# A change to a kernel

A Trainium2 kernel in raw Bass. Each change is traced through the code before it is run; then its result is given, and at the end why.

## The inputs

From the reference program:

~~~python
kernel_name = 'mk_adj_preln_d2_adj_512_28f7ba'
~~~

The reference program's inputs, by name, type and shape:

~~~text
x: float32 [128, 128, 512]
adj: float32 [128, 128]
L0_gnn_b: float32 [128]
L1_gnn_Wq: float32 [512, 512]
L1_gnn_bq: float32 [512]
L1_gnn_Wk: float32 [512, 512]
L1_gnn_bk: float32 [512]
L1_gnn_Wv: float32 [512, 512]
L1_gnn_bv: float32 [512]
~~~

## The kernel

This version passes the check below. Parts that the changes do not touch are left out, as marked.

~~~python
from contextlib import ExitStack
import numpy as np
import concourse.bass as bass
from concourse import mybir
ALU = mybir.AluOpType
ACT = mybir.ActivationFunctionType
F32 = mybir.dt.float32
F16 = mybir.dt.float16
U32 = mybir.dt.uint32
AX = mybir.AxisListType
P = 128
H, HD = 8, 64
GROUP = 4
RING = 8
X_RING, Y_RING = 10, 4
# ... lines 16 to 20 left out
UP_BITS = float((2 * 127 + 14) << 23)
PEAK_FLOOR = 2.0 ** -32
LOAD_AHEAD, MOMENTS_AHEAD, NORM_AHEAD, TURN_AHEAD, PREP_AHEAD = 7, 6, 5, 5, 2
# ... lines 24 to 30 stand in the diff
    KC = D // P
    VW = HD + 1
    VP = HD + 2
    with ExitStack() as ctx:
        def sb(name, shape, dt=F32):
            return ctx.enter_context(nc.sbuf_tensor(name, shape, dt))
        def ps(name, shape, dt=F32):
            return ctx.enter_context(nc.psum_tensor(name, shape, dt))
        def sem(name):
            return ctx.enter_context(nc.semaphore(name))
        ident = sb("ident", [P, P])
        ident16 = sb("ident16", [P, P], F16)
        adj_sb = sb("adj_sb", [P, P])
        mask8 = sb("mask8", [P, P])
# ... lines 45 to 52 stand in the diff
        pow2 = sb("pow2", [P, 4])
        up = sb("up", [P, 4])
        down = sb("down", [P, 4])
# ... lines 56 to 59 left out
        bqk_peak = sb("bqk_peak", [P, 2])
        w_peak = sb("w_peak", [P, 4])
        q_peaks = sb("q_peaks", [P, KC])
        bqk_up = sb("bqk_up", [P, 2, KC])
# ... lines 64 to 75 left out
        h32 = sb("h32", [P, 2, D])
        h16 = sb("h16", [P, 4, 2, D], F16)
        hT = sb("hT", [P, HT_GROUPS, 2, KC, GROUP, P], F16)
# ... lines 79 to 85 left out
        shifted = sb("shifted", [P, H, P])
        probs = sb("probs", [P, H, P])
        probs16 = sb("probs16", [P, 2, 2, H, P], F16)
        probsT = sb("probsT", [P, 2, 2, H, P], F16)
        scaled_sum = sb("scaled_sum", [P, 2, H // 2])
        out_scale = sb("out_scale", [P, 2, 2, H // 2])
        proj = ps("proj", [P, 4, 512])
        O_HIGH, AV_BANK = 2, 3
        sc = ps("sc", [P, 4, 512])
        QK_BANKS = (1, 0)
# ... lines 96 to 108 stand in the diff
        peak_done, peak_rows_ready, peak_all_done, scale_step, scale_done = (
            sem("peak_done"), sem("peak_rows_ready"), sem("peak_all_done"), sem("scale_step"), sem("scale_done"))
        floor_done, q_peaks_done = sem("floor_done"), sem("q_peaks_done")
        w_peak_done, down_done, undo_done, redo_done, bias_done, score_scale_done = (
            sem("w_peak_done"), sem("down_done"), sem("undo_done"), sem("redo_done"), sem("bias_done"), sem("score_scale_done"))
        mask_done, adjT_ready, heads_done, rests_done = sem("mask_done"), sem("adjT_ready"), sem("heads_done"), sem("rests_done")
        bn_done, mv_done, norm_step, norm_done = sem("bn_done"), sem("mv_done"), sem("norm_step"), sem("norm_done")
        h32_done, h_head_done, h_rest_done = sem("h32_done"), sem("h_head_done"), sem("h_rest_done")
        turned, ident16_done = sem("turned"), sem("ident16_done")
        hT_first = [sem(f"hT_first{i}") for i in range(GROUP)]
        hT_done = [sem(f"hT_done{i}") for i in range(GROUP)]
        a_ready, a_evac = sem("a_ready"), sem("a_evac")
        qk_ready, qk_evac, qk_head_done, qk_rest_done = sem("qk_ready"), sem("qk_evac"), sem("qk_head_done"), sem("qk_rest_done")
        v_ready, v_head_done, v_evac = sem("v_ready"), sem("v_head_done"), sem("v_evac")
        s_ready, masked_done, max_done, shifted_done, probs_done = (
            sem("s_ready"), sem("masked_done"), sem("max_done"), sem("shifted_done"), sem("probs_done"))
        probs_head_done, probs_rest_done = sem("probs_head_done"), sem("probs_rest_done")
        probsT_done = [sem(f"probsT_done{i}") for i in range(2)]
        o_ready, sum_done, out_scale_done, y_done = sem("o_ready"), sem("sum_done"), sem("out_scale_done"), sem("y_done")
        y_low_done, y_scaled, y_summed = sem("y_low_done"), sem("y_scaled"), sem("y_summed")
        probs_turned, last_probsT_done, last_o_ready = sem("probs_turned"), sem("last_probsT_done"), sem("last_o_ready")
        c_done, xc_done, x1_done = sem("c_done"), sem("xc_done"), sem("x1_done")
        def wait(eng, s, count):
            if not isinstance(count, int) or count > 0:
                eng.wait_ge(s, count)
        def in_range(base, k):
            return not isinstance(base, int) or 0 <= base + k < B
# ... lines 136 to 142 stand in the diff
                eng.wait_ge(hT_first[k], 1)
            else:
                eng.wait_ge(hT_done[k % GROUP], 4 * (k - k % GROUP))
        def adjacency_bank(m):
            return FIRST_BANKS[m] if m < len(FIRST_BANKS) else proj[:, AV_BANK, :]
        def v_bank(m):
            return proj[:, QK_BANKS[1] if m >= B - V_BEHIND and m % 2 else AV_BANK, :]
        def last_heads(half):
            return slice(H // 2 * half, H // 2 * half + H // 2)
        def probs_bank(half):
            return proj[:, AV_BANK if half == 0 else QK_BANKS[1], :].bitcast(F16)
# ... lines 154 to 161 left out
        def _(sp):
            def load(base, k):
                if in_range(base, k):
                    wait(sp, xc_done, base + k - X_RING + 1)
                    sp.dma_start(x_in[:, k % X_RING, :], x[base + k, :, :]).then_inc(x_loaded[k % X_RING], 16)
            def store(base, k):
                if in_range(base, k):
                    sp.wait_ge(y_done, base + k + 1)
                    sp.dma_start(out[base + k, :, :], y[:, (base + k) % Y_RING, :]).then_inc(y_stored[(base + k) % Y_RING], 16)
            load(0, 0)
            sp.dma_start(adj_sb[:, :], adj).then_inc(adj_loaded, 16)
            for k in range(1, GROUP):
                load(0, k)
            for c in range(KC):
                sp.dma_start(w_raw[:, 0, c, :], wq[c * P:(c + 1) * P, :]).then_inc(q_loaded[c], 16)
            sp.dma_start(w_raw[:, 1, :, :], wk.rearrange("(c p) n -> p c n", p=P)).then_inc(w_loaded[1], 16)
# ... lines 178 to 183 stand in the diff
                if in_range(base, k):
                    m = base + k
                    sp.wait_ge(h_rest_done, m + 1)
                    wait(sp, qk_ready, 2 * (m - m % GROUP - (HT_GROUPS - 1) * GROUP))
                    wait(sp, v_ready, m + 1 - HT_GROUPS * GROUP)
                    sp.dma_start_transpose(
                        group_T(k),
                        h16[:, k % 4, :, :].rearrange("p s n -> p (s n)")).then_inc(hT_done[k % GROUP], 16)
            def transpose_probs(base, k):
                if in_range(base, k):
                    sp.wait_ge(probs_rest_done, base + k + 1)
                    wait(sp, o_ready, base + k - 1)
                    sp.dma_start_transpose(probsT[:, k % 2, :, :, :].rearrange("p s h n -> p (s h) n"),
                                           probs16[:, k % 2, :, :, :].rearrange("p s h n -> p (s h n)")).then_inc(probsT_done[k % 2], 16)
# ... lines 198 to 207 left out
            def store_summed(i):
                m = BY_SCALAR[i]
# ... lines 210 to 216 stand in the diff
            transpose_probs(B, -4)
            store_summed(0)
            transpose_probs(B, -3)
# ... lines 220 to 227 stand in the diff
        def _(pool):
            pool.memset(ident[:, :], 0.0).then_inc(ident_step, 1)
# ... lines 230 to 235 left out
            pool.affine_select(out=ident[:, :], in_=ident[:, :], compare_op=ALU.not_equal, fill=1.0, base=0,
                               pattern=[[-1, P]], channel_multiplier=1).then_inc(ident_step, 1)
            pool.wait_ge(pool_const, 4)
            def norm_scales(base, k):
                if in_range(base, k):
                    r = k % 2
                    m = base + k
                    pool.wait_ge(mv_done, m + 1)
                    pool.tensor_tensor(var_eps[:, r, :], mean_var[:, r, 1:2], eps[:, :], ALU.add).then_inc(norm_step, 1)
                    pool.wait_ge(norm_step, 3 * m + 1)
                    pool.tensor_tensor(inv_std[:, r, :], var_eps[:, r, :], minus_half[:, :],
                                       ALU.pow).then_inc(norm_step, 1)
                    pool.wait_ge(norm_step, 3 * m + 2)
                    wait(pool, h_head_done, m - 1)
                    wait(pool, h32_done, m - 1)
                    pool.tensor_tensor(h_mul[:, r, :], inv_std[:, r, :].to_broadcast([P, 2]), plus_minus[:, :],
                                       ALU.mult).then_inc(norm_step, 1)
                    pool.wait_ge(norm_step, 3 * m + 3)
                    pool.tensor_tensor(h_add[:, r, :], mean_var[:, r, 0:1], h_mul[:, r, 1:2],
                                       ALU.mult).then_inc(norm_done, 1)
            def rest(base, k):
                if in_range(base, k):
                    pool.wait_ge(h32_done, base + k + 1)
                    pool.wait_ge(h_head_done, base + k + 1)
                    if in_range(base, k - 4):
                        pool.wait_ge(a_ready, base + k - 3)
                        wait_transposed(pool, base + k - 4)
                    pool.tensor_tensor(h16[:, k % 4, 1, :], h32[:, k % 2, :], h16[:, k % 4, 0, :],
                                       ALU.subtract).then_inc(h_rest_done, 1)
            def add_bv(base, k):
                if in_range(base, k):
                    m = base + k
                    pool.wait_ge(xc_done, m + 1)
                    pool.tensor_tensor(x1[:, k % RING, :], x1[:, k % RING, :], bv_rows[:, :], ALU.add).then_inc(x1_done, 1)
            def qk_rest(base, k, u):
                if in_range(base, k):
                    count = 2 * (base + k) + u % 2 + 1
                    pool.wait_ge(qk_evac, count)
                    pool.wait_ge(qk_head_done, count)
                    pool.tensor_tensor(qk_place(k, u, 1), qk32[:, u % 2, :], qk_place(k, u, 0),
                                       ALU.subtract).then_inc(qk_rest_done, 1)
            def probs_rest(base, k):
                if in_range(base, k):
                    pool.wait_ge(probs_head_done, base + k + 1)
# ... lines 280 to 293 stand in the diff
                qk_rest(base, k, u)
                if k == 0:
                    rest(base, 4)
                elif k == 1:
                    norm_scales(base, 7)
                else:
                    rest(base, k + NORM_AHEAD)
                qk_rest(base, k, u + 1)
                if k == 0:
                    rest(base, 5)
# ... lines 304 to 324 left out
            def add_x1(i):
                m = BY_SCALAR[i]
                pool.wait_ge(x1_done, m + 1)
                pool.wait_ge(y_scaled, i + 1)
                pool.tensor_tensor(y[:, m % Y_RING, :], y[:, m % Y_RING, :], x1[:, m % RING, :], ALU.add).then_inc(y_summed, 1)
            def last_rest(half):
# ... lines 331 to 337 stand in the diff
            add_x1(0)
            probs_rest(B, -3)
            add_x1(1)
# ... lines 341 to 347 stand in the diff
                if in_range(base, k):
                    m = base + k
                    act.wait_ge(norm_done, m + 1)
                    wait(act, h_rest_done, m - 1)
# ... lines 352 to 354 left out
                    args = dict(scale=h_mul[:, k % 2, 0:1], bias=h_add[:, k % 2, :])
                    nc.scalar.activation(h32[:, k % 2, :], x_in[:, k % X_RING, :], ACT.Relu, **args).then_inc(h32_done, 1)
                    nc.scalar.activation(h16[:, k % 4, 0, :], x_in[:, k % X_RING, :], ACT.Relu, **args).then_inc(h_head_done, 1)
            def qk_out(base, k, u):
                if in_range(base, k):
                    count = 2 * (base + k) + u % 2 + 1
# ... lines 361 to 364 left out
                    bias = bqk_up[:, u // KC, u % KC:u % KC + 1]
# ... lines 366 to 375 left out
            def exps(base, k):
                if in_range(base, k):
# ... lines 378 to 380 left out
                    nc.scalar.activation(probs16[:, k % 2, 0, :, :], shifted[:, :, :], ACT.Exp, scale=HD ** -0.5).then_inc(probs_head_done, 1)
                    wait(act, probs_rest_done, m)
                    nc.scalar.activation(probs[:, :, :], shifted[:, :, :], ACT.Exp, scale=HD ** -0.5).then_inc(probs_done, 1)
            def c_of(base, k):
                if in_range(base, k):
                    m = base + k
                    if isinstance(base, int) and m == 0:
# ... lines 388 to 394 stand in the diff
                    act.wait_ge(c_done, m + 1)
                    wait(act, y_done, m - RING + 1)
                    nc.scalar.activation(x1[:, k % RING, :], x_in[:, k % X_RING, :], ACT.Identity, bias=c_col[:, k % RING, :]).then_inc(xc_done, 1)
            def w_head(j, batch):
# ... lines 399 to 408 stand in the diff
            nc.scalar.activation(adjT[:, 0, :], proj[:, AV_BANK, 0:P], ACT.Identity, scale=up[:, 3:4]).then_inc(heads_done, 1)
            def turn_out(k):
                act.wait_ge(turned, k + 1)
                nc.scalar.activation(group_T(k), TURN_BANKS[k].bitcast(F16).rearrange("p (c n) -> p c n", n=P),
# ... lines 413 to 425 stand in the diff
                elif k == 1:
                    w_head(1, 2)
# ... lines 428 to 447 left out
            for k in range(ATTN_BEHIND, B):
                slot(0, k)
            v_head(B, -V_OUT_BEHIND)
            def scaled_out(i):
                m = BY_SCALAR[i]
                act.wait_ge(out_scale_done, m + 1)
                wait(act, y_stored[m % Y_RING], 16 * (m // Y_RING))
                for h in range(H):
                    last = nc.scalar.activation(y[:, m % Y_RING, h * HD:h * HD + HD], o_view(m)[:, h % 2, h // 2, 0:HD],
                                                ACT.Identity, scale=out_scale[:, m % 2, h % 2, h // 2:h // 2 + 1])
                last.then_inc(y_scaled, 1)
            def last_exps(half):
                heads = last_heads(half)
# ... lines 461 to 468 stand in the diff
                nc.scalar.activation(probsT[:, 1, :, last_heads(half), :],
                                     probs_bank(half).rearrange("p (s h n) -> p s h n", s=2, n=P), ACT.Copy).then_inc(last_probsT_done, 1)
# ... lines 471 to 475 left out
            scaled_out(0)
            exps(B, -3)
            v_head(B, -2)
            scaled_out(1)
# ... lines 480 to 489 stand in the diff
                if in_range(base, k):
                    m = base + k
                    dve.wait_ge(x_loaded[k % X_RING], 16 * (m // X_RING) + 16)
                    nc.vector.bn_stats(stats[:, k % 2, :], x_in[:, k % X_RING, :]).then_inc(bn_done, 1)
# ... lines 494 to 500 left out
            def adjacency_out(base, k):
                if in_range(base, k):
# ... lines 503 to 505 left out
                    rows = adjacency_bank(m)
# ... lines 507 to 531 left out
            def out_scale_of(m, count):
                if m >= B - 4:
                    dve.wait_ge(y_scaled, m - B + 5)
                dve.wait_ge(o_ready, m + 1)
                nc.vector.tensor_scalar(scaled_sum[:, :, :], o_view(m)[:, :, :, HD], redo[:, 2:3], None,
                                        ALU.mult).then_inc(sum_done, 1)
                dve.wait_ge(sum_done, count)
                nc.vector.reciprocal(out_scale[:, m % 2, :, :], scaled_sum[:, :, :]).then_inc(out_scale_done, 1)
            def attention_out(base, k, count=None):
                if in_range(base, k):
                    m = base + k
                    out_scale_of(m, count or m + 1)
                    dve.wait_ge(out_scale_done, count or m + 1)
                    dve.wait_ge(x1_done, m + 1)
                    wait(dve, y_stored[m % Y_RING], 16 * (m // Y_RING))
                    for h in HEAD_ORDER:
                        cols = slice(h * HD, h * HD + HD)
                        last = nc.vector.scalar_tensor_tensor(y[:, m % Y_RING, cols], o_view(m)[:, h % 2, h // 2, 0:HD],
                                                              out_scale[:, m % 2, h % 2, h // 2:h // 2 + 1],
                                                              x1[:, m % RING, cols], ALU.mult, ALU.add)
                        if h == H - 2:
                            last.then_inc(y_low_done, 1)
                    last.then_inc(y_done, 1)
            def last_softmax(half):
                heads = last_heads(half)
                wait(dve, shifted_done, B - 1)
                dve.wait_ge(s_ready, B)
                nc.vector.scalar_tensor_tensor(masked[:, heads, :], score_banks(B - 1)[:, half, :].rearrange("p (h n) -> p h n", n=P),
                                               score_scale[:, :], mask8[:, :].unsqueeze(1).to_broadcast([P, H // 2, P]),
                                               ALU.mult, ALU.add).then_inc(masked_done, 1)
                dve.wait_ge(masked_done, B + half)
                nc.vector.tensor_reduce(row_max[:, heads], masked[:, heads, :], AX.X, ALU.max).then_inc(max_done, 1)
                dve.wait_ge(max_done, B + half)
# ... lines 565 to 570 stand in the diff
                nc.vector.tensor_scalar(scaled_sum[:, half, :], o_view(m)[:, half, :, HD], redo[:, 2:3], None,
                                        ALU.mult).then_inc(sum_done, 1)
                dve.wait_ge(sum_done, count)
                nc.vector.reciprocal(out_scale[:, m % 2, half, :], scaled_sum[:, half, :]).then_inc(out_scale_done, 1)
                dve.wait_ge(out_scale_done, count)
                dve.wait_ge(x1_done, B)
                dve.wait_ge(y_stored[m % Y_RING], 16 * (m // Y_RING))
                for i in range(H // 2):
                    cols = slice((2 * i + half) * HD, (2 * i + half) * HD + HD)
                    last = nc.vector.scalar_tensor_tensor(y[:, m % Y_RING, cols], o_view(m)[:, half, i, 0:HD],
                                                          out_scale[:, m % 2, half, i:i + 1],
                                                          x1[:, m % RING, cols], ALU.mult, ALU.add)
                if half == 1:
                    last.then_inc(y_done, 1)
            def moments(k):
                stats_of(0, k)
                moments_wait(0, k)
                moments_of(0, k)
# ... lines 589 to 598 left out
            def scales_of(i):
# ... lines 600 to 606 left out
                nc.vector.tensor_scalar(up[:, c].bitcast(U32), pow2[:, c].bitcast(U32), -1.0, UP_BITS,
                                        ALU.mult, ALU.add).then_inc(scale_done, 1)
                nc.vector.tensor_scalar(down[:, c], pow2[:, c], 1.0 / (W_SCALE * H_SCALE), None, ALU.mult).then_inc(down_done, 1)
            def projection_scales(j, i):
                dve.wait_ge(down_done, i + 1)
                nc.vector.tensor_scalar(undo[:, j:j + 1], down[:, j:j + 1], 1.0 / P_SCALE, None, ALU.mult).then_inc(undo_done, 1)
                dve.wait_ge(scale_done, i + 1)
                nc.vector.tensor_scalar(redo[:, j:j + 1], up[:, j:j + 1], H_SCALE * P_SCALE, None, ALU.mult).then_inc(redo_done, 1)
                if j < 2:
                    dve.wait_ge(redo_done, i)
                    nc.vector.tensor_scalar(bqk_up[:, j, :], bqk[:, j, :], redo[:, j:j + 1], None, ALU.mult).then_inc(bias_done, 1)
            def w_rest(j, i, parts=range(KC)):
                for c in parts:
# ... lines 620 to 629 stand in the diff
                                        apply_absolute_value=True).then_inc(q_peaks_done, 1)
            nc.vector.memset(v16[:, 0, :, :, HD:VW].rearrange("p g h e -> p (g h) e"), 1.0).then_inc(mask_done, 1)
            dve.wait_ge(ident_step, 2)
            nc.vector.tensor_copy(ident16[:, :], ident[:, :]).then_inc(ident16_done, 1)
            moments(0)
            dve.wait_ge(adj_loaded, 16)
            dve.wait_ge(floor_done, 1)
            peak_of(3, adj_sb[:, :])
# ... lines 638 to 658 stand in the diff
            dve.wait_ge(q_peaks_done, KC)
            dve.wait_ge(floor_done, 2)
            peak_of(0, q_peaks[:, :])
            floored(0, 2)
            def turn_out(k):
                dve.wait_ge(turned, k + 1)
# ... lines 665 to 675 stand in the diff
            w_peak_of(1, 3)
            adjacency_out(0, 1)
            nc.vector.tensor_scalar(mask8[:, :], adj_sb[:, :], 0.0, -8e9, ALU.is_equal, ALU.mult).then_inc(mask_done, 1)
            moments(6)
            moments(7)
            scales_of(2)
            projection_scales(1, 2)
            w_rest(1, 2)
            dve.wait_ge(undo_done, 2)
            nc.vector.tensor_tensor(score_scale[:, :], undo[:, 0:1], undo[:, 1:2], ALU.mult).then_inc(score_scale_done, 1)
            dve.wait_ge(score_scale_done, 1)
            dve.wait_ge(mask_done, 2)
            def slot(base, k):
# ... lines 689 to 696 left out
                if k > 1:
                    stats_of(base, k + MOMENTS_AHEAD)
                    moments_wait(base, k + MOMENTS_AHEAD)
                    moments_of(base, k + MOMENTS_AHEAD)
                attention_out(base, k - Y_BEHIND)
            for k in range(B):
# ... lines 703 to 705 left out
                if k == 2:
                    w_peak_of(2, 4)
# ... lines 708 to 713 stand in the diff
            for k in range(-5, -1):
                softmax_masked(B, k)
                softmax_shift(B, k)
                v_rest(B, k)
                if k == -4 or k == -3:
                    out_scale_of(B + k - 2, B + k - 1)
            last_softmax(0)
            out_scale_of(B - 4, B - 3)
# ... lines 722 to 729 stand in the diff
            PAIRS = ((0, 0), (0, 1), (1, 0))
            def adjacency(base, k):
                if in_range(base, k):
                    pe.wait_ge(h_rest_done, base + k + 1)
# ... lines 734 to 739 stand in the diff
                    last.then_inc(a_ready, 1)
            def qk_chunk(base, k, u):
                if in_range(base, k):
                    if u == 0:
                        for i in range(GROUP):
                            wait_transposed(pe, base + k + i)
                    wait(pe, qk_evac, 2 * (base + k) - 1 + u % 2)
                    if u % 2 == 0:
# ... lines 748 to 754 stand in the diff
                                                    hT[:, k // GROUP % HT_GROUPS, t, c, :, :].rearrange("p g n -> p (g n)"),
                                                    start=(c == 0 and i == 0), stop=(c == KC - 1 and i == 2))
                    last.then_inc(qk_ready, 1)
            def v_rows(base, k):
                if in_range(base, k):
# ... lines 760 to 765 left out
                    pe.wait_ge(a_evac, min(m + V_BEHIND + PREP_AHEAD + 1, B))
                    for c in range(KC):
                        if base + k == 0:
                            pe.wait_ge(rests_done, 2 + 2 * KC + c)
                        for i, (s, t) in enumerate(PAIRS):
                            last = nc.tensor.matmul(v_bank(m), hT[:, m // GROUP % HT_GROUPS, s, c, k % GROUP, :],
                                                    w16[:, 2, t, c, :], start=(c == 0 and i == 0),
                                                    stop=(c == KC - 1 and i == 2))
                    last.then_inc(v_ready, 1)
            def scores(base, k):
                if in_range(base, k):
                    m = base + k
# ... lines 778 to 784 stand in the diff
                                rows = slice(half * HD, half * HD + HD)
                                last = nc.tensor.matmul(score_banks(m)[:, half, c * P:(c + 1) * P],
                                                        qkT[rows, k // GROUP % 2, s, 0, c, k % GROUP, :],
                                                        qkT[rows, k // GROUP % 2, t, 1, c, k % GROUP, :],
                                                        start=(i == 0), stop=(i == 2))
                    last.then_inc(s_ready, 1)
            def probs_times_v(base, k):
                if in_range(base, k):
                    m = base + k
# ... lines 794 to 799 stand in the diff
                        pe.wait_ge(masked_done, B - 1)
                    elif m == B - 2:
                        pe.wait_ge(y_done, B - 5)
                    else:
                        pe.wait_ge(y_scaled, 1 if m == B - 5 else 2)
                    for h in range(H):
                        for i, (s, t) in enumerate(PAIRS):
                            w = HD if t else VW
                            last = nc.tensor.matmul(o_view(m)[:, h % 2, h // 2, 0:w], probsT[:, k % 2, s, h % 2 * 4 + h // 2, :],
                                                    v16[:, t, k % GROUP, h, 0:w],
                                                    start=(i == 0), stop=(i == 2))
                    last.then_inc(o_ready, 1)
            def peak_to_rows(i):
                c = MATRICES[i]
                pe.wait_ge(peak_done, i + 1)
                nc.tensor.matmul(peak_rows[:, i, :], peak[:, c:c + 1].to_broadcast([P, P]), ident[:, :],
                                 start=True, stop=True).then_inc(peak_rows_ready, 1)
            pe.wait_ge(ident_step, 2)
# ... lines 818 to 823 stand in the diff
                    last = nc.tensor.transpose(TURN_BANKS[k].bitcast(F16)[:, i * P:(i + 1) * P],
                                               h16[:, k, i // KC, i % KC * P:(i % KC + 1) * P], ident16[:, :])
# ... lines 826 to 850 stand in the diff
                slot(0, k)
            def turn_last_probs(half):
                pe.wait_ge(probs_rest_done, B + half)
                pe.wait_ge(v_evac, B - 1 + half)
                for i in range(H):
                    last = nc.tensor.transpose(probs_bank(half)[:, i * P:(i + 1) * P],
                                               probs16[:, 1, i // 4, H // 2 * half + i % 4, :], ident16[:, :])
                last.then_inc(probs_turned, 1)
            def last_probs_times_v(half):
                pe.wait_ge(last_probsT_done, half + 1)
                pe.wait_ge(v_evac, B)
                pe.wait_ge(masked_done, B + half)
                for c in range(H // 2):
                    for i, (s, t) in enumerate(PAIRS):
                        w = HD if t else VW
                        last = nc.tensor.matmul(o_last[:, half, c, 0:w], probsT[:, 1, s, H // 2 * half + c, :],
# ... lines 867 to 901 left out
~~~

## The check

Each version is built for the chip and then run in the instruction-level simulator with its race detector on. The run must end, and the outputs must be finite and agree with the reference within bounds. A version can fail by a data race, a semaphore race, a deadlock, NaN or inf, wrong values, a read of memory that it has not written, or a refusal by the build. The simulator fills memory that was never written with NaN and refuses most reads of bytes that still belong to an earlier tile.

## Change 1, to the kernel above

~~~diff
--- before.py
+++ after.py
@@ -24,7 +24,7 @@
 ATTN_BEHIND, OUT_BEHIND, STORE_BEHIND = 5, 6, 7
 V_BEHIND, V_OUT_BEHIND, Y_BEHIND, BV_BEHIND = 5, 6, 6, 4
 HT_GROUPS = 3
-DVE_RESTS = 2
+FIRST_PART = 2
 def graph_layers(nc, x, adj, b0, wq, bq, wk, bk, wv, bv, out):
     B, N, D = x.shape
     assert N == P and D == H * HD and B % (2 * GROUP) == 0 and ATTN_BEHIND % 2 == 1
@@ -45,8 +45,8 @@
         adjT = sb("adjT", [P, 2, P], F16)
         w_raw = sb("w_raw", [P, 3, KC, D])
         w16 = sb("w16", [P, 3, 2, KC, D], F16)
-        bqk = sb("bqk", [P, 2, KC])
-        b0_col = sb("b0_col", [P, 1])
+        bias_rows = sb("bias_rows", [2 * KC + 1, P])
+        bias_cols = sb("bias_cols", [P, 2 * KC + 1])
         bv_rows = sb("bv_rows", [P, D])
         peak = sb("peak", [P, 4])
         peak_all = sb("peak_all", [P, 4])
@@ -96,13 +96,15 @@
         o_low = proj[:, 1:O_HIGH + 1, 0:H // 2 * VW].rearrange("p t (h e) -> p t h e", e=VW)
         o_late = sc[:, 0:2, 0:H // 2 * VW].rearrange("p t (h e) -> p t h e", e=VW)
         o_last = sc[:, 2:4, 0:H // 2 * VW].rearrange("p t (h e) -> p t h e", e=VW)
-        FIRST_BANKS = (proj[:, AV_BANK, :], sc[:, 0, :], sc[:, 1, :], sc[:, 2, :], sc[:, 3, :], proj[:, AV_BANK, :], sc[:, 0, :])
-        FIRST_FREE = (0, 0, 0, 0, 0, 1, 2)
+        FIRST_BANKS = (proj[:, AV_BANK, :], sc[:, 0, :], sc[:, 1, :], sc[:, 2, :], sc[:, 3, :], proj[:, AV_BANK, :], proj[:, O_HIGH, :])
+        FIRST_FREE = (0, 0, 0, 0, 0, 1, 0)
         TURN_BANKS = (proj[:, 0, :], proj[:, 1, :], sc[:, 3, :], sc[:, 1, :])
+        BIAS_BANK = sc[:, 2, 0:2 * KC + 1]
         peak_rows = proj[:, O_HIGH, :].rearrange("p (i n) -> p i n", n=P)
         x_loaded = [sem(f"x_loaded{i}") for i in range(X_RING)]
         y_stored = [sem(f"y_stored{i}") for i in range(Y_RING)]
-        adj_loaded, bias_loaded, bqk_loaded = sem("adj_loaded"), sem("bias_loaded"), sem("bqk_loaded")
+        adj_loaded, bv_loaded, bias_loaded = sem("adj_loaded"), sem("bv_loaded"), sem("bias_loaded")
+        bias_turned, bias_cols_done = sem("bias_turned"), sem("bias_cols_done")
         w_loaded = [sem(f"w_loaded{j}") for j in range(3)]
         q_loaded = [sem(f"q_loaded{c}") for c in range(KC)]
         ident_step, pool_const = sem("ident_step"), sem("pool_const")
@@ -136,7 +138,9 @@
         def qk_place(k, u, part):
             return qkT[:, k // GROUP % 2, part, u // KC, u % KC, :, :].rearrange("p g n -> p (g n)")
         MATRICES = (3, 0, 1, 2)
-        BY_SCALAR = (B - 6, B - 5, B - 4)
+        BY_SCALAR = (B - 6, B - 5, B - 4, B - 2)
+        bqk = bias_cols[:, 0:2 * KC].rearrange("p (j c) -> p j c", c=KC)
+        b0_col = bias_cols[:, 2 * KC:2 * KC + 1]
         HEAD_ORDER = tuple(range(0, H, 2)) + tuple(range(1, H, 2))
         def wait_transposed(eng, k):
             if k < GROUP:
@@ -178,6 +182,7 @@
             for k in range(GROUP, 2 * GROUP):
                 load(0, k)
             sp.dma_start(w_raw[:, 2, :, :], wv.rearrange("(c p) n -> p c n", p=P)).then_inc(w_loaded[2], 16)
+            sp.dma_start(bv_rows[:, :], bv.partition_broadcast(P)).then_inc(bv_loaded, 16)
             for k in range(2 * GROUP, X_RING):
                 load(0, k)
             def transpose(base, k):
@@ -210,7 +215,7 @@
                 sp.wait_ge(y_summed, i + 1)
                 sp.dma_start(out[m, :, :], y[:, m % Y_RING, :]).then_inc(y_stored[m % Y_RING], 16)
             def store_last(k):
-                sp.wait_ge(y_done, B + k + 1 - len(BY_SCALAR))
+                sp.wait_ge(y_done, B - len(BY_SCALAR) - (1 if k < -1 else 0))
                 sp.dma_start(out[B + k, :, :], y[:, (B + k) % Y_RING, :]).then_inc(y_stored[(B + k) % Y_RING], 16)
             store(B, -7)
             transpose_probs(B, -5)
@@ -220,8 +225,9 @@
             store_summed(1)
             transpose_probs(B, -2)
             store_summed(2)
-            for k in range(-3, 0):
-                store_last(k)
+            store_last(-3)
+            store_summed(3)
+            store_last(-1)
             for k in range(Y_RING):
                 sp.wait_ge(y_stored[k], 16 * (B // Y_RING))
         @block.gpsimd
@@ -280,14 +286,17 @@
                     pool.wait_ge(probs_done, base + k + 1)
                     pool.tensor_tensor(probs16[:, k % 2, 1, :, :], probs[:, :, :], probs16[:, k % 2, 0, :, :],
                                        ALU.subtract).then_inc(probs_rest_done, 1)
-            for k in range(GROUP):
-                norm_scales(0, k)
-            pool.wait_ge(h_rest_done, DVE_RESTS)
-            for k in range(DVE_RESTS, GROUP):
-                rest(0, k)
+            norm_scales(0, 0)
+            norm_scales(0, 1)
+            rest(0, 0)
+            norm_scales(0, 2)
+            rest(0, 1)
+            norm_scales(0, 3)
+            rest(0, 2)
+            rest(0, 3)
             norm_scales(0, 4)
             norm_scales(0, 5)
-            pool.wait_ge(bias_loaded, 32)
+            pool.wait_ge(bv_loaded, 16)
             assert (NORM_AHEAD, MOMENTS_AHEAD) == (5, 6)
             def early_slot(base, k):
                 u = 2 * (k % GROUP)
@@ -331,7 +340,7 @@
                 pool.wait_ge(probs_head_done, B + half)
                 pool.wait_ge(probs_done, B + half)
                 heads = last_heads(half)
-                pool.tensor_tensor(probs16[:, 1, 1, heads, :], probs[:, heads, :], probs16[:, 1, 0, heads, :],
+                pool.tensor_tensor(probs16[:, 1, 1, heads, :], shifted[:, heads, :], probs16[:, 1, 0, heads, :],
                                    ALU.subtract).then_inc(probs_rest_done, 1)
             probs_rest(B, -5)
             probs_rest(B, -4)
@@ -341,7 +350,7 @@
             probs_rest(B, -2)
             last_rest(0)
             add_x1(2)
-            last_rest(1)
+            add_x1(3)
         @block.scalar
         def _(act):
             def normalise(base, k):
@@ -388,7 +397,7 @@
                         act.wait_ge(down_done, 1)
                     act.wait_ge(a_evac, m + 1)
                     nc.scalar.activation(c_col[:, k % RING, :], a_max[:, k % RING, :], ACT.Relu, scale=down[:, 3:4],
-                                         bias=b0_col[:, :]).then_inc(c_done, 1)
+                                         bias=b0_col).then_inc(c_done, 1)
             def add_c(base, k):
                 if in_range(base, k):
                     m = base + k
@@ -399,10 +408,9 @@
                 act.wait_ge(scale_done, batch + 1)
                 for c in range(KC):
                     nc.scalar.activation(w16[:, j, 0, c, :], w_raw[:, j, c, :], ACT.Identity, scale=up[:, j:j + 1]).then_inc(heads_done, 1)
-            act.dma_start(b0_col[:, :], b0.rearrange("(p a) -> p a", a=1)).then_inc(bias_loaded, 16)
-            act.dma_start(bqk[:, 0, :], bq.rearrange("(c p) -> p c", p=P), allow_slow_non_contiguous=True).then_inc(bqk_loaded, 16)
-            act.dma_start(bqk[:, 1, :], bk.rearrange("(c p) -> p c", p=P), allow_slow_non_contiguous=True).then_inc(bqk_loaded, 16)
-            act.dma_start(bv_rows[:, :], bv.partition_broadcast(P)).then_inc(bias_loaded, 16)
+            act.dma_start(bias_rows[0:KC, :], bq.rearrange("(c p) -> c p", p=P)).then_inc(bias_loaded, 16)
+            act.dma_start(bias_rows[KC:2 * KC, :], bk.rearrange("(c p) -> c p", p=P)).then_inc(bias_loaded, 16)
+            act.dma_start(bias_rows[2 * KC:2 * KC + 1, :], b0.rearrange("(c p) -> c p", p=P)).then_inc(bias_loaded, 16)
             normalise(0, 0)
             act.wait_ge(scale_done, 1)
             act.wait_ge(adjT_ready, 1)
@@ -413,13 +421,11 @@
                                      ACT.Copy).then_inc(hT_first[k], 1)
             for k in range(1, GROUP):
                 normalise(0, k)
+            w_head(0, 1)
             turn_out(2)
-            w_head(0, 1)
-            act.wait_ge(bias_loaded, 32)
+            act.wait_ge(bias_cols_done, 1)
             def early_slot(base, k):
                 u = 2 * (k % GROUP)
-                if k == 4:
-                    w_head(2, 3)
                 qk_out(base, k, u)
                 if k == 0:
                     normalise(base, 4)
@@ -461,8 +467,8 @@
                 act.wait_ge(shifted_done, B + half)
                 act.wait_ge(probsT_done[1], (B - 2) * 8)
                 nc.scalar.activation(probs16[:, 1, 0, heads, :], shifted[:, heads, :], ACT.Exp, scale=HD ** -0.5).then_inc(probs_head_done, 1)
-                act.wait_ge(probs_rest_done, B - 1)
-                nc.scalar.activation(probs[:, heads, :], shifted[:, heads, :], ACT.Exp, scale=HD ** -0.5).then_inc(probs_done, 1)
+                act.wait_ge(probs_head_done, B + half)
+                nc.scalar.activation(shifted[:, heads, :], shifted[:, heads, :], ACT.Exp, scale=HD ** -0.5).then_inc(probs_done, 1)
             def last_probsT(half):
                 act.wait_ge(probs_turned, half + 1)
                 act.wait_ge(o_ready, B - 2)
@@ -480,10 +486,10 @@
             exps(B, -2)
             v_head(B, -1)
             last_exps(0)
-            scaled_out(2)
             last_exps(1)
             last_probsT(0)
-            last_probsT(1)
+            scaled_out(2)
+            scaled_out(3)
         @block.vector
         def _(dve):
             def stats_of(base, k):
@@ -565,6 +571,17 @@
                 dve.wait_ge(probs_done, B - 1)
                 nc.vector.tensor_tensor(shifted[:, heads, :], masked[:, heads, :],
                                         row_max[:, heads].unsqueeze(2).to_broadcast([P, H // 2, P]), ALU.subtract).then_inc(shifted_done, 1)
+            def last_rest(half):
+                dve.wait_ge(probs_head_done, B + half)
+                dve.wait_ge(probs_done, B + half)
+                heads = last_heads(half)
+                nc.vector.tensor_tensor(probs16[:, 1, 1, heads, :], shifted[:, heads, :], probs16[:, 1, 0, heads, :],
+                                   ALU.subtract).then_inc(probs_rest_done, 1)
+            def last_probsT(half):
+                dve.wait_ge(probs_turned, half + 1)
+                dve.wait_ge(o_ready, B - 2)
+                nc.vector.tensor_copy(probsT[:, 1, :, last_heads(half), :],
+                                     probs_bank(half).rearrange("p (s h n) -> p s h n", s=2, n=P)).then_inc(last_probsT_done, 1)
             def last_out(half, count):
                 m = B - 1
                 dve.wait_ge(last_o_ready, half + 1)
@@ -620,10 +637,6 @@
                     dve.wait_ge(heads_done, 2 + KC * (i - 1) + c)
                     nc.vector.scalar_tensor_tensor(w16[:, j, 1, c, :], w_raw[:, j, c, :], up[:, j:j + 1],
                                                           w16[:, j, 0, c, :], ALU.mult, ALU.subtract).then_inc(rests_done, 1)
-            def first_rest(k):
-                dve.wait_ge(h32_done, k + 1)
-                dve.wait_ge(h_head_done, k + 1)
-                nc.vector.tensor_tensor(h16[:, k, 1, :], h32[:, k % 2, :], h16[:, k, 0, :], ALU.subtract).then_inc(h_rest_done, 1)
             def q_peak_of(c):
                 dve.wait_ge(q_loaded[c], 16)
                 nc.vector.tensor_reduce(q_peaks[:, c:c + 1], w_raw[:, 0, c, :], AX.X, ALU.max,
@@ -638,21 +651,21 @@
             floored(3, 0)
             moments(1)
             scales_of(0)
-            first_rest(0)
-            dve.wait_ge(bqk_loaded, 32)
-            nc.vector.tensor_reduce(bqk_peak[:, :], bqk[:, :, :], AX.X, ALU.max, apply_absolute_value=True).then_inc(w_peak_done, 1)
+            stats_of(0, 2)
+            dve.wait_ge(bias_turned, 1)
+            nc.vector.tensor_copy(bias_cols[:, :], BIAS_BANK).then_inc(bias_cols_done, 1)
+            dve.wait_ge(bias_cols_done, 1)
+            nc.vector.tensor_reduce(bqk_peak[:, :], bqk, AX.X, ALU.max, apply_absolute_value=True).then_inc(w_peak_done, 1)
             dve.wait_ge(w_peak_done, 2)
             nc.vector.tensor_scalar(peak_floor[:, 0:2], bqk_peak[:, :], PEAK_FLOOR, None, ALU.max).then_inc(floor_done, 1)
-            stats_of(0, 2)
             dve.wait_ge(scale_done, 1)
             dve.wait_ge(heads_done, 1)
             nc.vector.scalar_tensor_tensor(adjT[:, 1, :], proj[:, AV_BANK, 0:P], up[:, 3:4], adjT[:, 0, :],
                                            ALU.mult, ALU.subtract).then_inc(rests_done, 1)
             moments_wait(0, 2)
             moments_of(0, 2)
-            first_rest(1)
+            moments(3)
             q_peak_of(0)
-            moments(3)
             q_peak_of(1)
             q_peak_of(2)
             q_peak_of(3)
@@ -665,11 +678,10 @@
                 nc.vector.tensor_copy(group_T(k), TURN_BANKS[k].bitcast(F16).rearrange("p (c n) -> p c n", n=P)).then_inc(hT_first[k], 1)
             turn_out(0)
             scales_of(1)
+            projection_scales(0, 1)
             turn_out(1)
-            projection_scales(0, 1)
-            w_rest(0, 1, (0,))
+            w_rest(0, 1)
             turn_out(3)
-            w_rest(0, 1, (1, 2, 3))
             moments(4)
             moments(5)
             adjacency_out(0, 0)
@@ -708,6 +720,8 @@
                 if k == 3:
                     scales_of(3)
                     projection_scales(2, 3)
+                    for c in range(KC):
+                        nc.vector.tensor_scalar(w16[:, 2, 0, c, :], w_raw[:, 2, c, :], up[:, 2:3], None, ALU.mult).then_inc(heads_done, 1)
                     w_rest(2, 3)
                     dve.wait_ge(redo_done, 3)
             v_rest(B, -V_OUT_BEHIND)
@@ -722,8 +736,10 @@
             v_rest(B, -1)
             last_softmax(1)
             attention_out(B, -3)
+            last_rest(1)
             last_out(0, B - 1)
-            attention_out(B, -2, B)
+            last_probsT(1)
+            out_scale_of(B - 2, B)
             last_out(1, B + 1)
         @block.tensor
         def _(pe):
@@ -734,6 +750,8 @@
                     m = base + k
                     wait(pe, a_evac, FIRST_FREE[m] if m < len(FIRST_FREE) else m)
                     wait(pe, v_evac, m - V_BEHIND - PREP_AHEAD)
+                    if m == len(FIRST_BANKS) - 1:
+                        pe.wait_ge(peak_all_done, len(MATRICES))
                     for i, (s, t) in enumerate(PAIRS):
                         last = nc.tensor.matmul(adjacency_bank(k), adjT[:, s, :], h16[:, k % 4, t, :],
                                                 start=(i == 0), stop=(i == 2))
@@ -748,7 +766,7 @@
                         wait(pe, y_low_done, base + k - Y_BEHIND)
                     j, col = u // KC, u % KC
                     for c in range(KC):
-                        if k < GROUP and col == 0:
+                        if k < GROUP and col <= 1:
                             pe.wait_ge(rests_done, 2 + j * KC + c)
                         for i, (s, t) in enumerate(PAIRS):
                             last = nc.tensor.matmul(proj[:, QK_BANKS[u % 2], :], w16[:, j, s, c, col * P:(col + 1) * P],
@@ -778,7 +796,7 @@
                     pe.wait_ge(qk_rest_done, 2 * (m - k % GROUP + GROUP))
                     wait(pe, masked_done, m - 1)
                     if m < 2:
-                        pe.wait_ge(a_evac, (len(FIRST_BANKS), len(FIRST_BANKS))[m])
+                        pe.wait_ge(a_evac, 2 * m + 3)
                     for c in range(KC):
                         for i, (s, t) in enumerate(PAIRS):
                             for half in range(2):
@@ -794,6 +812,8 @@
                     pe.wait_ge(probsT_done[k % 2], (m - k % 2) * 8 + 16)
                     pe.wait_ge(v_evac, m + 1)
                     wait(pe, qk_evac, min(2 * (m + OUT_BEHIND) + 1, 2 * B))
+                    if m == 0:
+                        pe.wait_ge(a_evac, len(FIRST_BANKS))
                     if m <= B - 6:
                         wait(pe, y_done, m)
                     elif m == B - 4:
@@ -818,6 +838,8 @@
             pe.wait_ge(adj_loaded, 16)
             nc.tensor.transpose(proj[:, AV_BANK, 0:P], adj_sb[:, :], ident[:, :]).then_inc(adjT_ready, 1)
             peak_to_rows(0)
+            pe.wait_ge(bias_loaded, 48)
+            nc.tensor.transpose(BIAS_BANK, bias_rows[:, :], ident[0:2 * KC + 1, 0:2 * KC + 1]).then_inc(bias_turned, 1)
             def turn(k):
                 pe.wait_ge(h_rest_done, k + 1)
                 for i in range(2 * KC):
@@ -826,25 +848,42 @@
                 last.then_inc(turned, 1)
             pe.wait_ge(ident16_done, 1)
             pe.wait_ge(rests_done, 1)
+            def first_chunk(part, rows):
+                graphs = slice(part * FIRST_PART, part * FIRST_PART + FIRST_PART)
+                for k in range(part * FIRST_PART, part * FIRST_PART + FIRST_PART):
+                    wait_transposed(pe, k)
+                for c in rows:
+                    pe.wait_ge(rests_done, 2 + c)
+                    for i, (s, t) in enumerate(PAIRS):
+                        last = nc.tensor.matmul(proj[:, QK_BANKS[0], part * FIRST_PART * P:(part + 1) * FIRST_PART * P],
+                                                w16[:, 0, s, c, 0:P],
+                                                hT[:, 0, t, c, graphs, :].rearrange("p g n -> p (g n)"),
+                                                start=(c == 0 and i == 0), stop=(c == KC - 1 and i == 2))
+                if part == 1:
+                    last.then_inc(qk_ready, 1)
             turn(0)
             adjacency(0, 0)
+            peak_to_rows(1)
             turn(1)
+            turn(2)
+            first_chunk(0, (0, 1))
+            turn(3)
+            first_chunk(0, (2, 3))
             adjacency(0, 1)
-            peak_to_rows(1)
-            turn(2)
-            turn(3)
+            first_chunk(1, range(KC))
             def slot(base, k):
                 u = 2 * (k % GROUP)
                 if k % 2:
                     scores(base, k - ATTN_BEHIND)
                     scores(base, k - ATTN_BEHIND + 1)
-                qk_chunk(base, k, u)
                 if k == 1:
                     peak_to_rows(2)
+                if k == 3:
+                    peak_to_rows(3)
+                if k > 0:
+                    qk_chunk(base, k, u)
                 adjacency(base, k + PREP_AHEAD)
                 qk_chunk(base, k, u + 1)
-                if k == 3:
-                    peak_to_rows(3)
                 probs_times_v(base, k - OUT_BEHIND)
                 v_rows(base, k - V_BEHIND)
             for k in range(B):
~~~

### Trace

1. Hunks in order.
- Constants: `DVE_RESTS` is replaced by `FIRST_PART = 2`.
- SBUF: `bqk` and `b0_col` become views of `bias_cols` [128, 9]; `bias_rows` [9, 128] is new.
- PSUM: first bank 6 becomes `proj[:, O_HIGH, :]`, and `BIAS_BANK` is sc bank 2, columns 0:9. Semaphores `bv_loaded`, `bias_turned` and `bias_cols_done` are new.
- `BY_SCALAR` gains B-2.
- SP: the bv load moves here; `store_last` counts change; `store_summed(3)` is added.
- Pool: start order changes, it waits on `bv_loaded`, `last_rest(0)` reads `shifted`, and `add_x1(3)` replaces `last_rest(1)`.
- ACT: bias row loads; `w_head(2, 3)` removed; exp written in place into `shifted`; tail reordered with `scaled_out(3)`.
- DVE: w2 heads, `last_rest(1)`, `last_probsT(1)`, and `out_scale_of(B - 2, B)`.
- PE: bias transpose, split first chunk, and moved peak matmuls and waits.

2. Bias path. Rows 0:4, 4:8 and 8:9 are filled by three DMAs of 16 each, and PE waits `bias_loaded, 48`. The transpose gives [128, 9] in fp32 into sc bank 2. DVE copies after `bias_turned, 1`, and ACT waits `bias_cols_done, 1` before its early slots. First bank 3 is sc 2, used by adjacency(3), which is after `adjacency(0, 1)`. That waits `rests_done` 1, and the DVE instruction behind it follows the bias copy on DVE with a `bias_cols_done` wait between them. Closed.

3. Bank `O_HIGH` for adjacency 6 also holds `peak_rows`. The added `pe.wait_ge(peak_all_done, len(MATRICES))` covers it, with `peak_to_rows(3)` in slot 3 and adjacency 6 in slot 4. `FIRST_FREE` 0 is therefore acceptable. probs_times_v(0) waits `a_evac` 7. scores 0 waits 3 (banks sc 0 and 1, graphs 1 and 2), and scores 1 waits 5 (sc 2 and 3, graphs 3 and 4). These agree.

4. First chunk. Part 0 covers graphs 0 and 1, columns 0:256; part 1 covers columns 256:512. Part 0 starts with c == 0, i == 0 and finishes c = 3 before part 1's start flag clears the bank's bits. adjacency(0, 1) between them writes sc 0, another bank. Part 0 is complete by then, so clearing bits loses no data. `qk_ready` gets one increment, and slot 0 skips its own chunk through `if k > 0`. TURN_BANKS[1] is proj 1, the same bank as QK_BANKS[0]. The wait on hT_first[1] in part 0 comes before the first write there. Closed.

5. `heads_done` now has two writers. ACT gives 1 + 4 + 4 = 9, and DVE has waited for 9 in `w_rest(1, 2)` (2 + 4 + 3) before it adds 10..13. `w_rest(2, 3)` waits 10..13, which only DVE can supply. No confusion of increments.

6. `y_done`: graphs 0..B-7 give B-6, B-3 gives B-5, and B-1 gives B-4. `store_last(-3)` waits B-4-1 = B-5 and `store_last(-1)` waits B-4. Both match. Y slot 2 for graph B-2 is guarded by the `y_stored` wait in `scaled_out`.

7. `last_probsT_done`: can DVE's copy meet the wait for half 0? DVE runs `last_out(0)` first, which waits `last_o_ready` 1, behind PE's wait for the first copy. Ordered.

8. `probs_rest_done`: Pool supplies counts up to B, then DVE supplies one for half 1. PE waits `B + half`, and SP waits B-1 for graph B-2. DVE's `last_rest(1)` waits `probs_head_done` and `probs_done` at B+1, both from ACT, and ACT no longer waits `probs_rest_done, B - 1`. Nothing printed puts Pool's `last_rest(0)` before DVE's increment. The only possible link is `attention_out(B, -3)` through `o_ready` B-2, if PE turns half 0 before that graph's product. PE's tail order is left out, so this stays possible, not proven.

9. In-place exp: the second activation writes `shifted` after waiting `probs_head_done, B + half`. Pool and DVE read it after `probs_done`. `probs` stays intact for graph B-2, which explains the dropped wait.

10. `out_scale_done` in the tail, DVE order. Graphs 0..B-7 give B-6. out_scale_of(B-6), (B-5) and (B-4) reach B-5, B-4 and B-3. attention_out(B, -3) reaches B-2. `last_out(0, B - 1)` makes B-1. `out_scale_of(B - 2, B)` makes B. `last_out(1, B + 1)` makes B+1.

11. What does ACT wait for graph B-2? `scaled_out(3)` has m = B-2 and runs `act.wait_ge(out_scale_done, m + 1)`, that is B-1. That count is reached by last_out(0)'s reciprocal into `out_scale[:, 1, 0, :]`. It is not the reciprocal for graph B-2, which writes `out_scale[:, 0, :, :]` and needs count B.

12. Does something else close it? The remaining wait is on `y_stored[2]`, for the store of B-6. There is no `o_ready` wait in `scaled_out`. The preceding ACT work, `scaled_out(2)`, waits B-3. DVE's `out_scale_of(B-2)` itself waits `y_scaled` 3, the increment of `scaled_out(2)`, so DVE may write slot 0 only once ACT is free to enter `scaled_out(3)`. ACT's read of `out_scale[:, 0]` and DVE's write of it have no order. The slot still holds graph B-4's scales, and the PSUM read of `o_view(B-2)` is not ordered after PE's product either. Engines run independently and synchronise only through semaphores, as the Trainium skill states in "Trainium Architecture — The Big Picture".

13. Deadlock check of the tail: out_scale_of(B-2) needs `y_scaled` 3, which needs ACT's `last_probsT(0)`, which needs Pool's rest for half 0 and the PE turn. No printed line makes these depend on that DVE point. No cycle is seen.

14. Weighing: step 12 holds on every schedule, because the count is one short and no other wait covers it. Step 8 is a possible semaphore race that depends on unseen PE order. Wrong values for graph B-2 would be a consequence of step 12. The expected first report is a data race on `out_scale` slot 0, or on the PSUM output of graph B-2, between ACT and DVE or PE.

Verdict before the run: it fails with a data race (chance of passing: 4 in 100).

### Result

The version failed with a semaphore race.

~~~text
SemaphoreRace: DVE (I-12551) increments semaphore 177:probs_rest_done from 128 to 129 and is not ordered after SP (I-1411)'s wait for it >= 127, which can be met by Pool (I-4757) (incremented it to 127) and also by this update: on hardware the wait may pass after either.
~~~

## Trying a fix

Step 8's fault: with B = 128, DVE's `last_rest(1)` makes 129 with no order behind Pool's 127, which SP counts, nor Pool's 128, which PE counts. DVE must wait for `probs_rest_done` 128. Steps 11 and 12 hold too: `scaled_out(3)` must wait for count B.

~~~diff
--- before.py
+++ after.py
@@ -457,5 +457,5 @@
             def scaled_out(i):
                 m = BY_SCALAR[i]
-                act.wait_ge(out_scale_done, m + 1)
+                act.wait_ge(out_scale_done, B if i == 3 else m + 1)
                 wait(act, y_stored[m % Y_RING], 16 * (m // Y_RING))
                 for h in range(H):
@@ -573,4 +573,5 @@
                                         row_max[:, heads].unsqueeze(2).to_broadcast([P, H // 2, P]), ALU.subtract).then_inc(shifted_done, 1)
             def last_rest(half):
+                dve.wait_ge(probs_rest_done, B + half - 1)
                 dve.wait_ge(probs_head_done, B + half)
                 dve.wait_ge(probs_done, B + half)
~~~

DVE's increment now follows both Pool increments that SP and PE count, and ACT reads graph B-2's scales only after their reciprocal, which itself follows PE's product. Pool's `last_rest(0)` needs no later DVE work, and `out_scale_of(B - 2, B)` needs only `scaled_out(2)`, so no printed cycle arises. The left-out PE tail order remains the main risk, together with a further race in the reordered tail that the first message hid. Chance of passing: 84 in 100.

The patched version failed with a data race.

~~~text
RaceCondition: Single-core race (core 0)
WRITE(scaled_sum) without proper synchronization with prior op READ(scaled_sum) which is DVE instruction #2208, but this WRITE is only synchronized with DVE instructions through #2207.
Prior Instruction I-12571 : DVE Reciprocal wait:S[sum_done]>=128 out=[dt.float32@out_scale_set:[[16, 128], [1, 8]]] in=[dt.float32@scaled_sum_set:[[8, 128], [1, 8]]]  update:S[out_scale_done]++1
Current Instruction I-12573 : DVE TensorScalarPtr wait:S[last_o_ready]>=2 out=[dt.float32@scaled_sum_set+4:[[8, 128], [1, 4]]] in=[dt.float32@sc_set+1600:[[2048, 128], [65, 4]], dt.float32@redo_set+2:[[3, 128], [1, 1]]] op0=AluOpType.mult reverse0=False op1=AluOpType.bypass reverse1=False apply_transpose=False is_tensor_scalar_addr=False is_scalar_tensor_tensor=False is_tensor_tensor_scan=False negate_second_output=False  update:S[sum_done]++1
~~~

### A second try, on top of the first

The semaphore race is gone; a data race that it hid now shows. I-12571 is the reciprocal of `out_scale_of(B - 2, B)`: it waits `sum_done` 128, reads `scaled_sum` and raises `out_scale_done` to 128. I-12573 is the `tensor_scalar` of `last_out(1, B + 1)`, which overwrites one half of `scaled_sum` after waiting only for `last_o_ready` 2. That wait reaches DVE work through #2207, not the reciprocal #2208. The change set this off by replacing `attention_out(B, -2, B)`, whose own `out_scale_done` wait stood between the two, with a bare `out_scale_of(B - 2, B)`. The write needs a wait for `out_scale_done` at `count - 1`, which is B for half 1. For half 0 it is B-2, already reached by `attention_out(B, -3)`.

~~~diff
--- before.py
+++ after.py
@@ -586,4 +586,5 @@
             def last_out(half, count):
                 m = B - 1
+                dve.wait_ge(out_scale_done, count - 1)
                 dve.wait_ge(last_o_ready, half + 1)
                 nc.vector.tensor_scalar(scaled_sum[:, half, :], o_view(m)[:, half, :, HD], redo[:, 2:3], None,
~~~

The reciprocal must have completed before `last_out(1)` writes `scaled_sum`, so the reported pair is ordered. Both awaited counts come from earlier DVE instructions, so the wait cannot close a cycle. The other reuses of `scaled_sum` have a later DVE completion wait between them. The run had reached the last DVE block; what remains is a fault in the final ACT, Pool or SP steps. Chance of passing: 88 in 100.

The patched version passed the check.

The run confirms the three waits together; the patched version was not run on a chip. They cure the faults but give up DVE's half-1 rest overlapping Pool's half 0. The wait for B-2 in half 0 adds no order. Step 12's PSUM claim is not settled by printed lines. The first try said that `out_scale_of(B - 2, B)` needs only `scaled_out(2)`; it also waits for `o_ready` at B-1, and it comes after `last_probsT(1)`, which waits for `probs_turned` 2. In the second try, what reaches #2207 is the `sum_done` wait, not the one on `last_o_ready`. "The other reuses" rests partly on left-out lines.

## Why change 1 failed

An increment that a wait for at least a count does not count, but by which the wait can also be met, must be ordered after that wait, or after the increments that the wait counts. DVE's increment to 129 was ordered neither after SP's wait for 127 nor after Pool's increment to 127. Before the change Pool alone incremented the semaphore.

A chip could be harmed (not run). The printed lines give no such order, and the report shows that the left-out PE lines do not give it either; the Trainium skill's "Trainium Architecture — The Big Picture" says engines synchronise only through semaphores. DVE's update on top of 126 could release SP early. The second message's rule: an overwrite must be ordered after the earlier read's completion, even on one engine. Whether a chip would be harmed by that pair was not tried.

The trace in hindsight. The forecast of a failure was right and its kind, a data race, was wrong, though step 8 found the right semaphore. It listed "SP waits B-1 for graph B-2", then asked only whether Pool's `last_rest(0)` precedes DVE's increment, and left the case to the unseen PE order. It never tested DVE's increment against SP's own wait: `probsT_done[1]` at (B - 2) * 8 = 1008 counts 63 transposes, the last being graph 125, so nothing printed there follows SP's wait for graph 126.

Step 9 explained the dropped ACT wait by the intact `probs` buffer alone. That wait also ordered ACT after Pool's count 127, and DVE through ACT.

Step 10 counted `out_scale_done` correctly through the tail but did not ask which wait lets `last_out(1)` overwrite `scaled_sum`; the run after the first try stopped there.

Step 12's fault on `out_scale_done` is sound for `out_scale`, and the patched version waits for B there, though no run tested that line alone. Its further claim about PSUM and PE's product was not established, since DVE's `last_out(0)` waits on PE first. Step 14 expected this race to be reported first, because step 8 had been left open; the semaphore race was reported first.

To carry over. When part of a job moves to another engine but keeps incrementing the same semaphore, check every lower-count wait on that semaphore, on all engines: where the wait can also be met by the new increment, that increment must be ordered after the wait or after the increments that the wait counts. Check also what order a removed wait carried besides guarding its buffer, and do so too where a call that contained a wait is replaced by a shorter one.
